# A change to a kernel

A Trainium2 kernel in raw Bass. Each change is traced through the code before it is run; then its result is given, and at the end why.

## The inputs

From the reference program:

~~~python
kernel_name = 'mk_macaron_d1_jaxref_r8_39ad1c'
~~~

The reference program's inputs, by name, type and shape:

~~~text
L0_attn_x: float32 [2, 1024, 128]
L0_attn_Wq: float32 [128, 128]
L0_attn_Wk: float32 [128, 128]
L0_attn_Wv: float32 [128, 128]
L0_attn_Wb: float32 [128, 4]
L0_attn_qc_w: float32 [128, 4]
L0_attn_kc_w: float32 [128, 4]
L0_attn_vc_w: float32 [128, 4]
L0_attn_fir_s: float32 [4, 32, 3]
L0_attn_fir_l: float32 [4, 32, 31]
L0_attn_gW1: float32 [640, 64]
L0_attn_gb1: float32 [64]
L0_attn_gW2: float32 [64, 4]
L0_attn_gb2: float32 [4]
L0_attn_temp: float32 [4]
L0_attn_eps_floor: float32 [4, 4]
L0_attn_onorm_w: float32 [32]
L0_attn_Wo: float32 [128, 128]
L0_ffn_gate_w: float32 [128, 8]
L0_ffn_gate_b: float32 [8]
L0_ffn_w1: float32 [8, 128, 512]
L0_ffn_b1: float32 [8, 512]
L0_ffn_w2: float32 [8, 512, 128]
L0_ffn_b2: float32 [8, 128]
~~~

## The kernel

This version passes the check below. Parts that the changes do not touch are left out, as marked.

~~~python
from contextlib import ExitStack
import concourse.bass as bass
from concourse import mybir
F32 = mybir.dt.float32
I32 = mybir.dt.int32
ALU = mybir.AluOpType
ACT = mybir.ActivationFunctionType
AX = mybir.AxisListType
P = 128
BANK = 512
LN_EPS = 1e-5
class Steps:
    def __init__(self, sem):
        self.sem, self.n = sem, 0
class Chain:
    def __init__(self, eng, steps):
        self.eng, self.steps, self.sem = eng, steps, steps.sem
    @property
    def n(self):
        return self.steps.n
    def link(self, ins):
        self.steps.n += 1
        ins.then_inc(self.sem, 1)
        return ins
    def wait(self):
        self.eng.wait_ge(self.sem, self.n)
    def step(self, ins):
        self.link(ins)
        self.wait()
def moe_ffn(nc, rep, cst, mem, banks, NT, NE, F):
    D = P
    FC = F // P
    MAXT = NT + NE - 1
    groups = [(g, min(4, MAXT - g)) for g in range(0, MAXT, 4)]
    X, b1T, a = mem["X"], mem["b1T"], mem["a"]
    XN, XNT = mem["XN"], mem["XNT"]
    xsort, ysort = mem["xsort"][rep], mem["ysort"]
    NB = 4
    HEAD = MAXT % NB + NB
    ident, before, ones, gw, gb = cst["ident"], cst["before"], cst["ones"], cst["gw"], cst["gb"]
    with ExitStack() as ctx:
        def sb(name, shape, dt=F32):
            return ctx.enter_context(nc.sbuf_tensor(f"{name}_{rep}", shape, dt))
        def sem(name):
            return ctx.enter_context(nc.semaphore(f"{name}_{rep}"))
# ... lines 46 to 49 left out
        stats = sb("stats", [P, NT, 6])
# ... lines 51 to 54 left out
        ex = sb("ex", [P, NT, NE])
        pb = sb("pb", [P, NT, NE])
        onehot = sb("onehot", [P, NT, NE])
        mx = sb("mx", [P, NT])
# ... lines 59 to 86 left out
        Y = sb("Y", [P, MAXT, D])
        G = sb("G", [P, NT, D])
# ... lines 89 to 113 left out
        NC = NT // 4
        def each_tile(eng, body):
            for t in range(HEAD):
                body(t, t % NB)
            with eng.Fori(HEAD, MAXT - 2 * NB + 1, NB) as i:
                for k in range(NB):
                    body(i + k, (HEAD + k) % NB)
            for t in range(MAXT - NB, MAXT):
                body(t, t % NB)
        def before_tile(t, n):
            return isinstance(t, int) and t < n
        def exists(t):
            return not isinstance(t, int) or t < MAXT
        with nc.Block() as block:
            @block.sync
            def _(sp):
                sp.dma_start(W1[:], a["L0_ffn_w1"].rearrange("e d f -> d e f")).then_inc(weights_in, 16)
                sp.dma_start(W2[:], a["L0_ffn_w2"].rearrange("e (j f) d -> f e j d", f=P)).then_inc(weights_in, 16)
                sp.dma_start(b2bc[:], a["L0_ffn_b2"].partition_broadcast(P)).then_inc(weights_in, 16)
                sp.wait_ge(scattered, 16 * NT)
                for c, (g, n) in enumerate(groups):
                    sp.dma_start(xs[:, g:g + n, :], xsort[g * P:(g + n) * P, :].rearrange("(t p) d -> p t d", p=P))\
                      .then_inc(x_loaded[c], 16)
                sp.wait_ge(y_stored, 16 * MAXT)
                for c in range(NC):
                    sp.dma_start(G[:, c * 4:(c + 1) * 4, :], ysort[c * 4 * P:(c + 1) * 4 * P, :].rearrange("(t p) d -> p t d", p=P))\
                      .then_inc(gathered[c], 16)
# ... lines 141 to 183 left out
                def up(t, s):
                    pe.wait_ge(w1_staged, t + 1)
                    if not before_tile(t, 2):
                        pe.wait_ge(h_ready, FC * t - FC)
                    for j in range(FC):
                        mm = pe.matmul(pH[s % 2][:, j * P:(j + 1) * P], w1s[:, s, j * P:(j + 1) * P],
                                       xT[:, bass.ds(t, 1), :], start=True, stop=True)
                    mm.then_inc(h_psum, 1)
                def tile_products(t, s):
                    if exists(t + 1):
                        up(t + 1, (s + 1) % NB)
                    e = pe.value_load(etile[0:1, bass.ds(t, 1)], min_val=0, max_val=NE - 1)
                    pe.wait_ge(h_ready, FC * t + FC)
                    if not before_tile(t, 2):
                        pe.wait_ge(y_ready, t - 1)
                    for j in range(FC):
                        mm = pe.matmul(pY[s % 2][:, 0:D], hT[:, s % 2, j, :], W2[:, bass.ds(e, 1), j, :],
                                       start=(j == 0), stop=(j == FC - 1))
                    mm.then_inc(y_psum, 1)
# ... lines 203 to 211 left out
                def gelu(t, s):
                    act.wait_ge(h_psum, t + 1)
                    if not before_tile(t, 2):
                        act.wait_ge(y_psum, t - 1)
                    for j in range(FC):
                        act.activation(hT[:, s % 2, j, :], pH[s % 2][:, j * P:(j + 1) * P], ACT.Gelu,
                                       bias=b1s[:, s, j:j + 1]).then_inc(h_ready, 1)
                each_tile(act, gelu)
            @block.vector
            def _(ve):
# ... lines 222 to 233 left out
                def ebc(ap):
                    return ap.unsqueeze(2).to_broadcast([P, NT, NE])
# ... lines 236 to 255 left out
                C = cum[:, 1:1 + NE * NT].rearrange("p (e t) -> p e t", t=NT)
# ... lines 257 to 276 left out
                def stage(t, s):
                    e = ve.value_load(etile[0:1, bass.ds(t, 1)], min_val=0, max_val=NE - 1)
                    if not before_tile(t, NB):
                        ve.wait_ge(h_psum, t - NB + 1)
                        ve.wait_ge(h_ready, FC * t - FC * (NB - 1))
                    ve.tensor_copy(b1s[:, s, :], b1T[:, bass.ds(e, 1), :])
                    ve.tensor_copy(b2t[:, bass.ds(t, 1), :], b2bc[:, bass.ds(e, 1), :])
                    ve.tensor_copy(w1s[:, s, :], W1[:, bass.ds(e, 1), :]).then_inc(w1_staged, 1)
                def take_y(t, s):
                    ve.wait_ge(y_psum, t + 1)
                    ve.tensor_tensor(Y[:, bass.ds(t, 1), :], pY[s % 2][:, 0:D], b2t[:, bass.ds(t, 1), :], ALU.add).then_inc(y_ready, 1)
                def around(t, s):
                    if exists(t + NB - 1):
                        stage(t + NB - 1, (s + NB - 1) % NB)
                    if not before_tile(t, 1):
                        take_y(t - 1, (s + NB - 1) % NB)
# ... lines 293 to 323 left out
def attn_project(nc, cst, mem, banks, B, L, NH):
    NT, NG, TB = B * L // P, B * L // BANK, 4
    DK = P // NH
    X, XN, XNT = mem["X"], mem["XN"], mem["XNT"]
    QT, KT, KBT, K, KB, V, VB, VP = (mem[n] for n in ("QT", "KT", "KBT", "K", "KB", "V", "VB", "VP"))
    ident = cst["ident"]
    TAPS, PAD = cst["convw"].shape[2], VP.shape[2] - L
    with ExitStack() as ctx:
        def sb(name, shape, dt=F32):
            return ctx.enter_context(nc.sbuf_tensor(f"a_{name}", shape, dt))
        def sem(name):
            return ctx.enter_context(nc.semaphore(f"a_{name}"))
        ln = {"stats": sb("stats", [P, NT, 6]), "mv": sb("mv", [P, NT, 2]), "vare": sb("vare", [P, NT]), "rstd": sb("rstd", [P, NT])}
        PRE = [sb(f"PRE{w}", [P, B, TAPS - 1 + L]) for w in range(3)]
        CV = [sb(f"CV{w}", [P, B, L]) for w in range(3)]
        Q = sb("Q", [P, NT, P])
        SQ = [sb("SQ0", [P, NT, P]), XN]
# ... lines 341 to 443 left out
            def _(gp):
                layernorm(None, gp, X, XN, ln, None, var_ready, rstd_ready, xn_ready, cst["neghalf"], NT)
                gp.wait_ge(beta_ready, 1)
                gp.wait_ge(raw_taken, 3 * NG)
                gp.tensor_tensor(VB[:].rearrange("p t (h d) -> p (t h) d", h=NH), V[:].rearrange("p t (h d) -> p (t h) d", h=NH),
                                 beta[:].rearrange("p t h -> p (t h)").unsqueeze(2).to_broadcast([P, NT * NH, DK]), ALU.mult).then_inc(vb_ready, 1)
# ... lines 450 to 483 left out
                def bc(ap):
                    return ap.rearrange("p t h -> p (t h)").unsqueeze(2).to_broadcast([P, NT * NH, DK])
                def heads(ap):
                    return ap.rearrange("p t (h d) -> p (t h) d", h=NH)
# ... lines 488 to 491 left out
def attn_delta(nc, cst, mem, banks, B, L, NH):
    C = 32
    NT, TB, DK = B * L // P, 4, P // NH
    CT = P // C
    TH = NT // B
    NG = NT // TB
    QT, KT, KBT, K, KB, VB, VP = (mem[n] for n in ("QT", "KT", "KBT", "K", "KB", "VB", "VP"))
    FS, FL, DEL = (mem[n] for n in ("FS", "FL", "DEL"))
    PAD = VP.shape[2] - L
    NL = 4
    STEPS = NL * NG
    KL = cst["firl"].shape[1]
    POOL_TAPS = 16
    with ExitStack() as ctx:
        def sb(name, shape, dt=F32):
            return ctx.enter_context(nc.sbuf_tensor(f"d_{name}", shape, dt))
        def sem(name):
            return ctx.enter_context(nc.semaphore(f"d_{name}"))
        ATP = sb("ATP", [P, NG, BANK])
        TP = sb("TP", [P, NG, BANK])
        TMP = sb("TMP", [P, 2, BANK])
        TT = sb("TT", [P, 2, BANK])
        BD = sb("BD", [P, 4, TB * NH, P])
        WT = sb("WT", [P, NT * P])
        UT = sb("UT", [P, 2, BANK])
        U = sb("U", [P, NT, P])
        SB = sb("SB", [P, B, P])
        FLP = mem["XN"][:].rearrange("p (b t) c -> p b (t c)", b=B)
        TAP = sb("TAP", [P, L])
# ... lines 521 to 536 left out
        def spread_dst(slot, a):
            return BD[a * C:(a + 1) * C, slot, :, a * C:(a + 1) * C]
        def blocks(ap):
            return ap.rearrange("p (s n) -> p s n", n=C)
        def all_blocks(ap):
            return blocks(ap).unsqueeze(2).to_broadcast([P, TB * NH, CT, C])
        def product(pe, bank, lhs, slot):
            for t in range(TB):
                for a in range(NH):
                    mm = pe.matmul(bank[a * C:(a + 1) * C, t * P:(t + 1) * P], lhs(t, a), BD[:, slot, t * NH + a, :], start=True, stop=True)
            return mm
        def o_bank(b, t):
            return banks[4 + 2 * b + t % 2]
        with nc.Block() as block:
            @block.tensor
            def _(pe):
                for g in range(NG):
                    if g >= 2:
                        pe.wait_ge(at_ready, g - 1)
                    for t in range(TB):
                        for c in range(CT):
                            for h in range(NH):
                                rows, cols = slice(h * DK, (h + 1) * DK), slice((g * TB + t) * P + c * C, (g * TB + t) * P + (c + 1) * C)
                                mm = pe.matmul(banks[6 + g % 2][h * C:(h + 1) * C, t * P + c * C:t * P + (c + 1) * C],
                                               KT[rows, cols], KBT[rows, cols], start=True, stop=True)
                    mm.then_inc(at_psum, 1)
                def transposes(i):
                    pe.wait_ge(t_ready, i + 1)
                    if i >= 2:
                        pe.wait_ge(*((tt_ready, i - 1) if i - 2 < STEPS else (bd_ready, i - 1)))
                    for t in range(TB):
                        tr = pe.transpose(banks[2 + i % 2][:, t * P:(t + 1) * P], TP[:, i % NG, t * P:(t + 1) * P], cst["ident"][:])
                    tr.then_inc(tt_psum, 1)
                def second(i):
                    pe.wait_ge(z_ready, i + 1)
                    pe.wait_ge(tt_ready, i + 1)
                    if i >= 2:
                        pe.wait_ge(t_ready, NG + i - 1)
                    product(pe, banks[4 + i % 2], lambda t, a: TT[:, i % 2, t * P + a * C:t * P + (a + 1) * C], 2 + i % 2).then_inc(tz_psum, 1)
# ... lines 576 to 586 left out
                def u0(g):
                    pe.wait_ge(ut_ready, g + 1)
                    for t in range(TB):
                        tr = pe.transpose(banks[g % 2][:, t * P:(t + 1) * P], UT[:, g % 2, t * P:(t + 1) * P], cst["ident"][:])
                    tr.then_inc(u0_psum, 1)
                for g in range(NG):
                    i = STEPS + g
# ... lines 594 to 606 left out
                for g in range(NG):
                    for h in range(NH):
# ... lines 609 to 611 left out
                        for t in range(TB):
                            cols = slice((g * TB + t) * P, (g * TB + t + 1) * P)
                            mm = pe.matmul(banks[h][:, t * P:(t + 1) * P], KT[rows, cols], QT[rows, cols], start=True, stop=True)
                        mm.then_inc(m_psum, 1)
                pe.wait_ge(m_ready, NG * NH)
                pe.wait_ge(wt_ready, NG)
                pe.wait_ge(sb_zero, 1)
                def intra(b, t, h):
                    tile = b * TH + t
                    return pe.matmul(o_bank(b, t)[:, h * DK:(h + 1) * DK], BD[:, tile // TB, tile % TB * NH + h, :],
                                     U[:, tile, h * DK:(h + 1) * DK], start=False, stop=True, skip_group_check=True)
                for n in range(L // C):
                    c, t = n % CT, n // CT
                    rows = slice(c * C, (c + 1) * C)
                    for b in range(B):
                        cols = slice((b * TH + t) * P + c * C, (b * TH + t) * P + (c + 1) * C)
                        i = n * B + b
                        if n > 0:
                            pe.wait_ge(s_ready, i - B + 1)
                        pe.matmul(banks[b][rows, 0:P], WT[:, cols], SB[:, b, :], start=True, stop=True).then_inc(ws_psum, 1)
                        if c == 0 and t >= 2:
                            pe.wait_ge(o_taken, (t - 2) * B + b + 1)
                        pe.matmul(o_bank(b, t)[rows, 0:P], QT[:, cols], SB[:, b, :], start=True, stop=True)
                        if t > 0:
                            mm = intra(b, t - 1, c)
                            if c == CT - 1:
                                mm.then_inc(o_psum, 1)
                    for b in range(B):
                        tile, i = b * TH + t, n * B + b
                        pe.wait_ge(u_ready, i + 1)
                        pe.matmul(banks[2 + b][:, 0:P], K[rows, tile, :], U[rows, tile, :], start=(n == 0),
                                  stop=(n == L // C - 1), skip_group_check=True).then_inc(s_psum, 1)
                for b in range(B):
                    for h in range(NH):
                        mm = intra(b, TH - 1, h)
                    mm.then_inc(o_psum, 1)
            @block.scalar
            def _(act):
                for g in range(NG):
                    act.wait_ge(at_psum, g + 1)
                    act.activation(ATP[:, g, :], banks[6 + g % 2][:], ACT.Copy, scale=-1.0).then_inc(at_ready, 1)
                act.wait_ge(bd_zero, 1)
                for i in range(STEPS):
# ... lines 655 to 661 left out
                    if i >= 2:
                        act.wait_ge(tz_psum, i - 1)
                    act.activation(TT[:, i % 2, :], banks[2 + i % 2][:], ACT.Copy).then_inc(tt_ready, 1)
                for g in range(NG):
                    i = STEPS + g
# ... lines 667 to 674 left out
                    act.wait_ge(wt_psum, g + 1)
                    act.activation(WT[:, g * BANK:(g + 1) * BANK], banks[7][:], ACT.Copy).then_inc(wt_ready, 1)
                for t in range(TH):
                    for b in range(B):
                        act.wait_ge(o_psum, t * B + b + 1)
                        act.activation(DEL[:, b * TH + t, :], o_bank(b, t)[:, 0:P], ACT.Copy).then_inc(o_taken, 1)
            @block.gpsimd
            def _(gp):
# ... lines 683 to 686 left out
                for k in range(POOL_TAPS):
                    for b in range(B):
                        lag = KL - 1 - k
                        src, coef = VP[:, b, PAD - lag:PAD - lag + L], f[:, k:k + 1].to_broadcast([P, L])
                        if n > 0:
                            gp.wait_ge(pool_fir, n)
                        gp.tensor_tensor(FLP[:, b, :] if k == 0 else TAP[:], src, coef, ALU.mult).then_inc(pool_fir, 1)
                        n += 1
                        if k > 0:
# ... lines 696 to 699 left out
            def _(ve):
# ... lines 701 to 704 left out
                def fir(count):
                    for dst, f, first, k in taps[done[0]:done[0] + count]:
                        for b in range(B):
                            lag = f.shape[1] - 1 - k
                            src = VP[:, b, PAD - lag:PAD - lag + L]
                            if k == first:
                                ve.tensor_scalar(dst[:, b, :], src, f[:, k:k + 1], None, ALU.mult).then_inc(fir_step, 1)
                            else:
                                ve.wait_ge(fir_step, B * done[0] + b - B + 1)
                                ve.scalar_tensor_tensor(dst[:, b, :], src, f[:, k:k + 1], dst[:, b, :], ALU.mult, ALU.add).then_inc(fir_step, 1)
                        done[0] += 1
                def stacked(ap):
                    return ap.unsqueeze(1).to_broadcast([P, TB * CT, C])
                for g in range(NG):
# ... lines 719 to 725 left out
                def add(i):
                    ve.wait_ge(tz_psum, i + 1)
                    ve.wait_ge(t_ready, i + 1)
                    ve.tensor_tensor(TP[:, i % NG, :], TP[:, i % NG, :], banks[4 + i % 2][:], ALU.add).then_inc(t_ready, 1)
# ... lines 730 to 738 left out
                def take_u0(g):
                    ve.wait_ge(u0_psum, g + 1)
                    ve.tensor_copy(U[:, g * TB:(g + 1) * TB, :], banks[g % 2][:].rearrange("p (t c) -> p t c", c=P)).then_inc(u0_ready, 1)
# ... lines 742 to 749 left out
                for g in range(NG):
                    for h in range(NH):
                        ve.wait_ge(m_psum, g * NH + h + 1)
                        ve.tensor_tensor(BD[:, g, :, :].rearrange("p (t h) c -> p t h c", h=NH)[:, :, h, :], banks[h][:].rearrange("p (t c) -> p t c", c=P),
                                         cst["mmask"][:].unsqueeze(1).to_broadcast([P, TB, P]), ALU.mult).then_inc(m_ready, 1)
                ve.wait_ge(u0_ready, NG)
                for n in range(L // C):
# ... lines 757 to 772 left out
def attn_mix(nc, cst, mem, banks, B, L, NH):
    NT, NG, TB, DK = B * L // P, B * L // BANK, 4, P // NH
    NB, NP = 4, NH // 2
    X, XNT, V, VP, FS, FL, DEL = (mem[n] for n in ("X", "XNT", "V", "VP", "FS", "FL", "DEL"))
    PAD = VP.shape[2] - L
    R = 2 * NB * NH
    ident = cst["ident"]
    with ExitStack() as ctx:
        def sb(name, shape, dt=F32):
            return ctx.enter_context(nc.sbuf_tensor(f"m_{name}", shape, dt))
        def sem(name):
            return ctx.enter_context(nc.semaphore(f"m_{name}"))
        FSt, FLt = sb("FSt", [P, NT, P]), sb("FLt", [P, NT, P])
        DELT = sb("DELT", [P, NT * P])
        SQ = sb("SQ", [P, 2, NB, TB, P])
        SQM = sb("SQM", [P, TB, P])
        ms = sb("ms", [P, NT, NB, NH])
        ST = sb("ST", [P, NT, 2, NB, NH])
        STT = sb("STT", [R, NT * P])
        G = sb("G", [P, 2, NP, BANK])
        lg = sb("lg", [P, NT, NH, NB])
        mx = sb("mx", [P, NT, NH])
        ex = sb("ex", [P, NT, NH, NB])
        MIX = sb("MIX", [P, NT, P])
        TMP = sb("TMP", [P, TB, P])
        PM = sb("PM", [P, 2, TB, P])
        PT = sb("PT", [P, TB, P])
        os_ = sb("os", [P, NT, NH])
        ro = sb("ro", [P, NT, NH])
        OT = sb("OT", [P, 2, BANK])
        pool_step = sem("pool_step")
        tr_psum, tr_taken = sem("tr_psum"), sem("tr_taken")
        sq_ready, sq_read = sem("sq_ready"), sem("sq_read")
        ms_ready, rms_ready = sem("ms_ready"), sem("rms_ready")
        st_psum, st_taken = sem("st_psum"), sem("st_taken")
        gate_psum, gelu_ready = sem("gate_psum"), sem("gelu_ready")
        logit_psum, logit_read = sem("logit_psum"), sem("logit_read")
# ... lines 810 to 813 left out
        oT_psum, oT_taken = sem("oT_psum"), sem("oT_taken")
        out_psum, x_added = sem("out_psum"), sem("x_added")
        tok = [FSt, FLt, DEL, V]
        def by_chan(br, c):
            b, o = c * BANK // L, c * BANK % L
            if br == 2:
                return DELT[:, c * BANK:(c + 1) * BANK]
            if br == 3:
                return VP[:, b, PAD + o:PAD + o + BANK]
            return (FS, FL)[br][:, b, o:o + BANK]
        def tiles(c):
            return slice(c * TB, (c + 1) * TB)
        with nc.Block() as block:
            @block.tensor
            def _(pe):
                def branches(c):
                    for br in range(3):
                        i = c * 3 + br
                        if i >= 2:
                            pe.wait_ge(tr_taken, i - 1)
                        for t in range(TB):
                            n = c * TB + t
                            src = DEL[:, n, :] if br == 2 else (FS, FL)[br][:, n * P // L, n * P % L:n * P % L + P]
                            tr = pe.transpose(banks[i % 2][:, t * P:(t + 1) * P], src, ident[:])
                        tr.then_inc(tr_psum, 1)
                def stats(c):
                    pe.wait_ge(rms_ready, c + 1)
                    if c > 0:
                        pe.wait_ge(st_taken, c)
                    for t in range(TB):
                        tr = pe.transpose(banks[2][0:R, t * P:(t + 1) * P], ST[:, c * TB + t, :, :, :].rearrange("p k b h -> p (k b h)"), ident[:])
                    tr.then_inc(st_psum, 1)
                def gate(c):
                    cols = slice(c * BANK, (c + 1) * BANK)
                    pe.wait_ge(tr_taken, 3 * c + 3)
                    for hp in range(NP):
                        i = c * NP + hp
                        bank = banks[4 + i % 4]
                        if i >= 4:
                            pe.wait_ge(gelu_ready, i - 3)
                        pe.matmul(bank[:], cst["w1x"][:], XNT[:, cols], start=True, stop=False)
                        for br in range(NB):
                            pe.matmul(bank[:], cst["wbr"][:, br, hp, :], by_chan(br, c), start=False, stop=False)
                        pe.wait_ge(st_taken, c + 1)
                        pe.matmul(bank[:], cst["wst"][:, hp, :], STT[:, cols], start=False, stop=True).then_inc(gate_psum, 1)
                def logits(c):
                    pe.wait_ge(gelu_ready, (c + 1) * NP)
                    if c >= 1:
                        pe.wait_ge(logit_read, c)
                    if c >= 2:
                        pe.wait_ge(x_added, c - 1)
                    for t in range(TB):
                        for hp in range(NP):
                            o = t * NH * NB + hp * 2 * NB
                            mm = pe.matmul(banks[3][:, o:o + 2 * NB], G[:, c % 2, hp, t * P:(t + 1) * P], cst["w2bd"][:], start=True, stop=True)
                    mm.then_inc(logit_psum, 1)
                def output(c):
                    pe.wait_ge(o_ready, c + 1)
                    pe.wait_ge(st_taken, NG)
                    if c > 0:
                        pe.wait_ge(oT_taken, c)
                    for t in range(TB):
                        tr = pe.transpose(banks[2][:, t * P:(t + 1) * P], MIX[:, c * TB + t, :], ident[:])
                    tr.then_inc(oT_psum, 1)
                    pe.wait_ge(oT_taken, c + 1)
                    pe.wait_ge(logit_read, min(c + 2, NG))
                    if c > 0:
                        pe.wait_ge(x_added, c)
                    for t in range(TB):
                        mm = pe.matmul(banks[3][:, t * P:(t + 1) * P], OT[:, c % 2, t * P:(t + 1) * P], cst["wo"][:], start=True, stop=True)
                    mm.then_inc(out_psum, 1)
                branches(0)
                branches(1)
                stats(0)
                gate(0)
                for c in range(1, NG):
                    if c + 1 < NG:
                        branches(c + 1)
                    stats(c)
                    gate(c)
                    if c < NG - 1:
                        logits(c - 1)
                for c in range(NG - 2):
                    output(c)
                    logits(c + NG - 2)
                output(NG - 2)
                output(NG - 1)
            @block.scalar
            def _(act):
                dst = [FSt[:].rearrange("p t c -> p (t c)"), FLt[:].rearrange("p t c -> p (t c)"), DELT[:]]
                def branches(c):
                    for k, br in enumerate((2, 3, 0, 1)):
                        if br < 2:
                            i = c * 3 + br
                            act.wait_ge(tr_psum, i + 1)
                            act.activation(dst[br][:, c * BANK:(c + 1) * BANK], banks[i % 2][:], ACT.Copy).then_inc(tr_taken, 1)
                            act.wait_ge(tr_taken, i + 1)
                        if c >= 2:
                            act.wait_ge(sq_read, (c - 2) * NB + k + 1)
                        act.activation(SQ[:, c % 2, k, :, :], tok[br][:, tiles(c), :], ACT.Square).then_inc(sq_ready, 1)
                    i = c * 3 + 2
                    act.wait_ge(tr_psum, i + 1)
                    act.activation(dst[2][:, c * BANK:(c + 1) * BANK], banks[i % 2][:], ACT.Copy).then_inc(tr_taken, 1)
                def stats(c):
                    act.wait_ge(ms_ready, c + 1)
                    act.activation(ST[:, tiles(c), 0, :, :].rearrange("p t b h -> p t (b h)"), ms[:, tiles(c), :, :].rearrange("p t b h -> p t (b h)"),
                                   ACT.Sqrt).then_inc(rms_ready, 1)
                    act.wait_ge(st_psum, c + 1)
                    act.activation(STT[:, c * BANK:(c + 1) * BANK], banks[2][0:R, :], ACT.Copy).then_inc(st_taken, 1)
                def gelu(c):
                    if c >= 2:
                        act.wait_ge(logit_psum, c - 1)
                    for hp in range(NP):
                        i = c * NP + hp
                        act.wait_ge(gate_psum, i + 1)
                        act.activation(G[:, c % 2, hp, :], banks[4 + i % 4][:], ACT.Gelu, bias=cst["gb1"][:, 0:1]).then_inc(gelu_ready, 1)
                def exp(c):
                    act.wait_ge(shifted, c + 1)
                    act.activation(ex[:, tiles(c), :, :], lg[:, tiles(c), :, :], ACT.Exp).then_inc(exp_done, 1)
                def mix_square(c):
                    act.wait_ge(mix_ready, c + 1)
                    if c > 0:
                        act.wait_ge(os_ready, c)
                    act.activation(SQM[:], MIX[:, tiles(c), :], ACT.Square).then_inc(mixsq_ready, 1)
                def output(c):
                    act.wait_ge(oT_psum, c + 1)
                    if c >= 2:
                        act.wait_ge(out_psum, c - 1)
                    act.activation(OT[:, c % 2, :], banks[2][:], ACT.Copy).then_inc(oT_taken, 1)
                branches(0)
                branches(1)
                stats(0)
                branches(2)
                stats(1)
                gelu(0)
                branches(3)
                exp(0)
                stats(2)
                gelu(1)
                mix_square(0)
                stats(3)
                gelu(2)
                exp(1)
                mix_square(1)
                output(0)
                gelu(3)
                exp(2)
                mix_square(2)
                output(1)
                exp(3)
                mix_square(3)
                output(2)
                output(3)
            def h3(ap):
                return ap.rearrange("p t (h d) -> p (t h) d", h=NH)
            def weight(c, br):
                return ex[:, tiles(c), :, :].rearrange("p t h b -> p (t h) b")[:, :, br:br + 1].to_broadcast([P, TB * NH, DK])
            @block.gpsimd
            def _(gp):
                ch = Chain(gp, Steps(pool_step))
                for c in range(NG):
# ... lines 975 to 983 left out
                    gp.tensor_tensor(ro[:, tiles(c), :], os_[:, tiles(c), :],
                                     cst["neghalf"][:, 0:1].to_broadcast([P, TB * NH]).rearrange("p (t h) -> p t h", t=TB), ALU.pow).then_inc(ro_ready, 1)
            @block.vector
            def _(ve):
                ch = Chain(ve, cst["dve_steps"])
                def stats(c):
                    for k, br in enumerate((2, 3, 0, 1)):
                        if br < 2:
                            ve.wait_ge(tr_taken, c * 3 + br + 1)
                        ve.tensor_reduce(ST[:, tiles(c), 1, br, :], tok[br][:, tiles(c), :].rearrange("p t (h d) -> p t h d", h=NH), AX.X, ALU.max)
                        ve.wait_ge(sq_ready, c * NB + k + 1)
                        ve.tensor_reduce(ms[:, tiles(c), br, :], SQ[:, c % 2, k, :, :].rearrange("p t (h d) -> p t h d", h=NH), AX.X, ALU.add).then_inc(sq_read, 1)
                    ve.wait_ge(sq_read, (c + 1) * NB)
                    m = ms[:, tiles(c), :, :].rearrange("p t b h -> p (t b h)")
                    ve.tensor_scalar(m, m, 1.0 / DK, 1e-8, ALU.mult, ALU.max).then_inc(ms_ready, 1)
                flat = [P, TB * NH, NB]
                def mix(c):
                    l = lg[:, tiles(c), :, :].rearrange("p t h b -> p (t h) b")
                    e = ex[:, tiles(c), :, :].rearrange("p t h b -> p (t h) b")
                    m = mx[:, tiles(c), :].rearrange("p t h -> p (t h)")
                    def by_row(ap):
                        return ap.unsqueeze(2).to_broadcast(flat)
                    ve.wait_ge(logit_psum, c + 1)
                    ve.tensor_tensor(l, banks[3][:, 0:TB * NH * NB].rearrange("p (r b) -> p r b", b=NB),
                                     cst["gb2"][:].unsqueeze(1).to_broadcast(flat), ALU.add).then_inc(logit_read, 1)
                    ve.wait_ge(logit_read, c + 1)
                    ch.step(ve.tensor_tensor(lg[:, tiles(c), :, :], lg[:, tiles(c), :, :],
                                             cst["rtemp"][:].unsqueeze(1).unsqueeze(3).to_broadcast([P, TB, NH, NB]), ALU.mult))
                    ch.step(ve.tensor_reduce(m, l, AX.X, ALU.max))
                    ve.tensor_tensor(l, l, by_row(m), ALU.subtract).then_inc(shifted, 1)
                    ve.wait_ge(exp_done, c + 1)
                    ch.step(ve.tensor_reduce(m, e, AX.X, ALU.add))
                    ch.step(ve.reciprocal(m, m))
                    ch.step(ve.tensor_tensor(e, e, by_row(m), ALU.mult))
                    fl = ex[:, tiles(c), :, :].rearrange("p t h b -> p t (h b)")
                    ch.step(ve.tensor_tensor(fl, fl, cst["floor"][:].rearrange("p h b -> p (h b)").unsqueeze(1).to_broadcast([P, TB, NH * NB]), ALU.max))
                    ch.step(ve.tensor_reduce(m, e, AX.X, ALU.add))
                    ch.step(ve.reciprocal(m, m))
                    ve.tensor_tensor(e, e, by_row(m), ALU.mult).then_inc(weights_ready, 1)
                    ve.wait_ge(weights_ready, c + 1)
                    M = MIX[:, tiles(c), :]
                    ve.tensor_tensor(h3(M), h3(FSt[:, tiles(c), :]), weight(c, 0), ALU.mult)
                    ch.step(ve.tensor_tensor(h3(TMP[:]), h3(FLt[:, tiles(c), :]), weight(c, 1), ALU.mult))
                    ch.step(ve.tensor_tensor(M, M, TMP[:], ALU.add))
                    ve.wait_ge(pool_mix, c + 1)
                    ve.tensor_tensor(M, M, PM[:, c % 2, :, :], ALU.add).then_inc(mix_ready, 1)
                    ve.wait_ge(mixsq_ready, c + 1)
                    o = os_[:, tiles(c), :].rearrange("p t h -> p (t h)")
                    ch.step(ve.tensor_reduce(o, h3(SQM[:]), AX.X, ALU.add))
                    ve.tensor_scalar(o, o, 1.0 / DK, 1e-5, ALU.mult, ALU.add).then_inc(os_ready, 1)
                def normalise(c):
                    ve.wait_ge(ro_ready, c + 1)
                    ve.wait_ge(mix_ready, c + 1)
                    M = MIX[:, tiles(c), :]
                    ve.tensor_tensor(h3(M), h3(M), ro[:, tiles(c), :].rearrange("p t h -> p (t h)").unsqueeze(2).to_broadcast([P, TB * NH, DK]), ALU.mult).then_inc(o_ready, 1)
                def add_x(c):
                    ve.wait_ge(out_psum, c + 1)
                    ve.tensor_tensor(X[:, tiles(c), :], X[:, tiles(c), :], banks[3][:].rearrange("p (t c) -> p t c", c=P), ALU.add).then_inc(x_added, 1)
                for c in range(NG - 1):
                    stats(c)
                for c in range(NG):
                    mix(c)
                    if c == 0:
                        stats(NG - 1)
                    else:
                        add_x(c - 1)
                    normalise(c)
                add_x(NG - 1)
def attn_consts(nc, cst, a, banks, NH, pad_zero):
    C, DK, NB, NP = 32, P // NH, 4, NH // 2
    HID = P
    U_ = a["L0_attn_gW1"].shape[1]
    with ExitStack() as ctx:
        def sb(name, shape, dt=F32):
            return ctx.enter_context(nc.sbuf_tensor(f"c_{name}", shape, dt))
        def sem(name):
            return ctx.enter_context(nc.semaphore(f"c_{name}"))
# ... lines 1061 to 1066 left out
        NLOAD = [0]
        with nc.Block() as block:
            @block.sync
            def _(sp):
                def ld(dst, src):
                    sp.dma_start(dst, src).then_inc(loaded, 16)
                    NLOAD[0] += 16
# ... lines 1074 to 1100 left out
            def _(gp):
                n = [0]
                def sel_(dst, src, op, base, pattern, cm, last=False):
                    gp.wait_ge(step, n[0])
                    gp.affine_select(out=dst, in_=src, compare_op=op, fill=0.0, base=base, pattern=pattern,
                                     channel_multiplier=cm).then_inc(step, 1)
                    n[0] += 1
# ... lines 1108 to 1135 left out
                gp.wait_ge(step, n[0])
                gp.tensor_copy(full[:, 1, :], cst["ident"][:]).then_inc(masks, 1)
            @block.vector
            def _(ve):
# ... lines 1140 to 1150 left out
                ve.tensor_scalar(cst["wo"][:], cst["wo"][:], onrep[:, 0:1], None, ALU.mult)
# ... lines 1152 to 1157 left out
            def _(pe):
                pe.wait_ge(masks, 1)
                pe.wait_ge(loaded, NLOAD[0])
                for i in range(2):
                    pe.matmul(banks[i][:], cst["blk"][:], wm[:].rearrange("p b n u -> p (b n u)")[:, i * BANK:(i + 1) * BANK], start=True, stop=True)
                for i in range(8):
                    w = (wr, wx)[i // NB]
                    mm = pe.matmul(banks[2][0:8 * NH, 0:NP * P], sel[:, i, :, :].rearrange("p b h -> p (b h)"),
                                   w[:, i % NB, :, :].rearrange("p n u -> p (n u)"), start=(i == 0), stop=(i == 7))
                mm.then_inc(ps, 1)
def program(nc, a):
    x, out = a["L0_attn_x"], a["out"]
    B, L, D = x.shape
    NT = B * L // P
    NE, _, F = a["L0_ffn_w1"].shape
    FC = F // P
    MAXT = NT + NE - 1
    NH = a["L0_attn_Wb"].shape[1]
    with ExitStack() as ctx:
        def sb(name, shape, dt=F32):
            return ctx.enter_context(nc.sbuf_tensor(name, shape, dt))
        def sem(name):
            return ctx.enter_context(nc.semaphore(name))
        banks = [ctx.enter_context(nc.psum_tensor(f"bank{i}", [P, BANK], F32)) for i in range(8)]
        X = sb("X", [P, NT, D])
        XN = sb("XN", [P, NT, D])
        XNT = sb("XNT", [P, NT * P])
        b1rows = sb("b1rows", [NE * FC, P])
        b1T = sb("b1T", [P, NE, FC])
        cst = {
            "dve_steps": Steps(sem("dve_step")),
            "ident": sb("ident", [P, P]), "before": sb("before", [P, P]), "ones": sb("ones", [P, P]),
            "gw": sb("gw", [P, NE]), "gb": sb("gb", [P, NE]), "neghalf": sb("neghalf", [P, 1]),
            "falling": sb("falling", [P, NE]), "tilestart": sb("tilestart", [P, NT]), "tileno": sb("tileno", [P, MAXT]),
            "blk": sb("blk", [P, P]), "mmask": sb("mmask", [P, P]),
# ... lines 1193 to 1199 left out
        xsort = [nc.dram_tensor(f"xsort{i}", (MAXT * P, D + 1), F32, kind="Internal").ap() for i in range(2)]
        ysort = nc.dram_tensor("ysort", ((NT + MAXT) * P, D), F32, kind="Internal").ap()
# ... lines 1202 to 1205 left out
        pad = start.enter_context(nc.sbuf_tensor("pad", [P, MAXT, D + 1], F32))
        with nc.Block() as block:
            @block.sync
            def _(sp):
                sp.dma_start(X[:], x.rearrange("b (n p) d -> p (b n) d", p=P)).then_inc(x_in, 16)
                sp.wait_ge(x_in, 16)
            @block.scalar
            def _(act):
                act.dma_start(b1rows[:], a["L0_ffn_b1"].rearrange("e (j f) -> (e j) f", f=P)).then_inc(small_in, 16)
                act.dma_start(cst["gw"][:], a["L0_ffn_gate_w"]).then_inc(small_in, 16)
                act.dma_start(cst["gb"][:], a["L0_ffn_gate_b"].partition_broadcast(P)).then_inc(small_in, 16)
                act.wait_ge(consts, 3)
                for i in range(2):
                    act.dma_start(xsort[i].rearrange("(t p) d -> p t d", p=P), pad[:]).then_inc(pad_zero, 16)
                act.wait_ge(b1_psum, 1)
                act.activation(b1T[:].rearrange("p e j -> p (e j)"), banks[7][:, 0:NE * FC], ACT.Copy)
            @block.gpsimd
            def _(gp):
                gp.memset(cst["ident"][:], 0.0).then_inc(pool_step, 1)
                gp.memset(pad[:], 0.0).then_inc(pool_step, 1)
                gp.memset(cst["ones"][:], 1.0).then_inc(pool_step, 1)
# ... lines 1227 to 1231 left out
                gp.affine_select(out=cst["ident"][:], in_=cst["ident"][:], compare_op=ALU.not_equal, fill=1.0,
                                 base=0, pattern=[[-1, P]], channel_multiplier=1).then_inc(consts, 1)
                gp.iota(pad[:, :, D], [[P, MAXT]], base=NT * P, channel_multiplier=1, allow_small_or_imprecise_dtypes=True).then_inc(consts, 1)
                gp.affine_select(out=cst["before"][:], in_=cst["ones"][:], compare_op=ALU.is_gt, fill=0.0,
                                 base=0, pattern=[[1, P]], channel_multiplier=-1).then_inc(consts, 1)
            @block.tensor
            def _(pe):
                pe.wait_ge(small_in, 48)
                pe.wait_ge(consts, 3)
                pe.transpose(banks[7][:, 0:NE * FC], b1rows[:], cst["ident"][0:NE * FC, 0:NE * FC]).then_inc(b1_psum, 1)
        attn_consts(nc, cst, a, banks, NH, pad_zero)
        start.close()
        moe_ffn(nc, 0, cst, mem, banks, NT, NE, F)
        with ExitStack() as attn:
            PAD = a["L0_attn_fir_l"].shape[2] - 1
            def ab(name, shape):
                mem[name] = attn.enter_context(nc.sbuf_tensor(name, shape, F32))
# ... lines 1249 to 1253 left out
            with ExitStack() as delta:
                def db(name, shape):
                    mem[name] = delta.enter_context(nc.sbuf_tensor(name, shape, F32))
# ... lines 1257 to 1266 left out
            def _(sp):
                sp.dma_start(out.rearrange("b (n p) d -> p (b n) d", p=P), X[:]).then_inc(stored, 16)
                sp.wait_ge(stored, 16)
_INS = ['L0_attn_x', 'L0_attn_Wq', 'L0_attn_Wk', 'L0_attn_Wv', 'L0_attn_Wb', 'L0_attn_qc_w', 'L0_attn_kc_w',
# ... lines 1271 to 1273 left out
def kernel(**inputs):
# ... lines 1275 to 1279 left out
    for name in _INS:
        v = np.ascontiguousarray(inputs[name])
        arrays["in_" + name] = v
        aps[name] = nc.dram_tensor("in_" + name, v.shape, mybir.dt.from_np(v.dtype), kind="ExternalInput").ap()
    aps["out"] = nc.dram_tensor("out_0", inputs['L0_attn_x'].shape, F32, kind="ExternalOutput").ap()
# ... lines 1285 to 1288 left out
~~~

## The check

Each version is built for the chip and then run in the instruction-level simulator with its race detector on. The run must end, and the outputs must be finite and agree with the reference within bounds. A version can fail by a data race, a semaphore race, a deadlock, NaN or inf, wrong values, a read of memory that it has not written, or a refusal by the build. The simulator fills memory that was never written with NaN and refuses most reads of bytes that still belong to an earlier tile.

## Change 1, to the kernel above

~~~diff
--- before.py
+++ after.py
@@ -847,6 +847,8 @@
                     cols = slice(c * BANK, (c + 1) * BANK)
                     pe.wait_ge(tr_taken, 3 * c + 3)
                     for hp in range(NP):
+                        if hp == 1 and c > 0:
+                            logits(c - 1)
                         i = c * NP + hp
                         bank = banks[4 + i % 4]
                         if i >= 4:
@@ -860,8 +862,6 @@
                     pe.wait_ge(gelu_ready, (c + 1) * NP)
                     if c >= 1:
                         pe.wait_ge(logit_read, c)
-                    if c >= 2:
-                        pe.wait_ge(x_added, c - 1)
                     for t in range(TB):
                         for hp in range(NP):
                             o = t * NH * NB + hp * 2 * NB
@@ -869,33 +869,28 @@
                     mm.then_inc(logit_psum, 1)
                 def output(c):
                     pe.wait_ge(o_ready, c + 1)
-                    pe.wait_ge(st_taken, NG)
+                    pe.wait_ge(tr_taken, 3 * NG)
                     if c > 0:
                         pe.wait_ge(oT_taken, c)
                     for t in range(TB):
-                        tr = pe.transpose(banks[2][:, t * P:(t + 1) * P], MIX[:, c * TB + t, :], ident[:])
+                        tr = pe.transpose(banks[1][:, t * P:(t + 1) * P], MIX[:, c * TB + t, :], ident[:])
                     tr.then_inc(oT_psum, 1)
                     pe.wait_ge(oT_taken, c + 1)
-                    pe.wait_ge(logit_read, min(c + 2, NG))
                     if c > 0:
                         pe.wait_ge(x_added, c)
                     for t in range(TB):
-                        mm = pe.matmul(banks[3][:, t * P:(t + 1) * P], OT[:, c % 2, t * P:(t + 1) * P], cst["wo"][:], start=True, stop=True)
+                        mm = pe.matmul(banks[0][:, t * P:(t + 1) * P], OT[:, c % 2, t * P:(t + 1) * P], cst["wo"][:], start=True, stop=True)
                     mm.then_inc(out_psum, 1)
-                branches(0)
-                branches(1)
-                stats(0)
-                gate(0)
-                for c in range(1, NG):
-                    if c + 1 < NG:
-                        branches(c + 1)
+                for c in range(NG - 1):
+                    branches(c)
+                for c in range(NG):
                     stats(c)
                     gate(c)
-                    if c < NG - 1:
-                        logits(c - 1)
-                for c in range(NG - 2):
-                    output(c)
-                    logits(c + NG - 2)
+                    if c == 0:
+                        branches(NG - 1)
+                    if c >= 2:
+                        output(c - 2)
+                logits(NG - 1)
                 output(NG - 2)
                 output(NG - 1)
             @block.scalar
@@ -939,30 +934,30 @@
                     act.wait_ge(oT_psum, c + 1)
                     if c >= 2:
                         act.wait_ge(out_psum, c - 1)
-                    act.activation(OT[:, c % 2, :], banks[2][:], ACT.Copy).then_inc(oT_taken, 1)
+                    act.activation(OT[:, c % 2, :], banks[1][:], ACT.Copy).then_inc(oT_taken, 1)
                 branches(0)
                 branches(1)
+                branches(2)
                 stats(0)
-                branches(2)
-                stats(1)
                 gelu(0)
                 branches(3)
+                stats(1)
                 exp(0)
                 stats(2)
                 gelu(1)
+                exp(1)
                 mix_square(0)
                 stats(3)
                 gelu(2)
-                exp(1)
+                output(0)
+                exp(2)
                 mix_square(1)
-                output(0)
                 gelu(3)
-                exp(2)
-                mix_square(2)
                 output(1)
                 exp(3)
+                mix_square(2)
+                output(2)
                 mix_square(3)
-                output(2)
                 output(3)
             def h3(ap):
                 return ap.rearrange("p t (h d) -> p (t h) d", h=NH)
@@ -997,12 +992,11 @@
                     m = ms[:, tiles(c), :, :].rearrange("p t b h -> p (t b h)")
                     ve.tensor_scalar(m, m, 1.0 / DK, 1e-8, ALU.mult, ALU.max).then_inc(ms_ready, 1)
                 flat = [P, TB * NH, NB]
-                def mix(c):
+                def by_row(ap):
+                    return ap.unsqueeze(2).to_broadcast(flat)
+                def logits(c):
                     l = lg[:, tiles(c), :, :].rearrange("p t h b -> p (t h) b")
-                    e = ex[:, tiles(c), :, :].rearrange("p t h b -> p (t h) b")
                     m = mx[:, tiles(c), :].rearrange("p t h -> p (t h)")
-                    def by_row(ap):
-                        return ap.unsqueeze(2).to_broadcast(flat)
                     ve.wait_ge(logit_psum, c + 1)
                     ve.tensor_tensor(l, banks[3][:, 0:TB * NH * NB].rearrange("p (r b) -> p r b", b=NB),
                                      cst["gb2"][:].unsqueeze(1).to_broadcast(flat), ALU.add).then_inc(logit_read, 1)
@@ -1011,6 +1005,9 @@
                                              cst["rtemp"][:].unsqueeze(1).unsqueeze(3).to_broadcast([P, TB, NH, NB]), ALU.mult))
                     ch.step(ve.tensor_reduce(m, l, AX.X, ALU.max))
                     ve.tensor_tensor(l, l, by_row(m), ALU.subtract).then_inc(shifted, 1)
+                def mix(c):
+                    e = ex[:, tiles(c), :, :].rearrange("p t h b -> p (t h) b")
+                    m = mx[:, tiles(c), :].rearrange("p t h -> p (t h)")
                     ve.wait_ge(exp_done, c + 1)
                     ch.step(ve.tensor_reduce(m, e, AX.X, ALU.add))
                     ch.step(ve.reciprocal(m, m))
@@ -1027,6 +1024,7 @@
                     ch.step(ve.tensor_tensor(M, M, TMP[:], ALU.add))
                     ve.wait_ge(pool_mix, c + 1)
                     ve.tensor_tensor(M, M, PM[:, c % 2, :, :], ALU.add).then_inc(mix_ready, 1)
+                def mean_square(c):
                     ve.wait_ge(mixsq_ready, c + 1)
                     o = os_[:, tiles(c), :].rearrange("p t h -> p (t h)")
                     ch.step(ve.tensor_reduce(o, h3(SQM[:]), AX.X, ALU.add))
@@ -1041,13 +1039,19 @@
                     ve.tensor_tensor(X[:, tiles(c), :], X[:, tiles(c), :], banks[3][:].rearrange("p (t c) -> p t c", c=P), ALU.add).then_inc(x_added, 1)
                 for c in range(NG - 1):
                     stats(c)
-                for c in range(NG):
-                    mix(c)
-                    if c == 0:
-                        stats(NG - 1)
-                    else:
-                        add_x(c - 1)
-                    normalise(c)
+                logits(0)
+                stats(NG - 1)
+                for c in range(NG + 1):
+                    if c < NG:
+                        mix(c)
+                    if c >= 2:
+                        add_x(c - 2)
+                    if c >= 1:
+                        normalise(c - 1)
+                    if c + 1 < NG:
+                        logits(c + 1)
+                    if c < NG:
+                        mean_square(c)
                 add_x(NG - 1)
 def attn_consts(nc, cst, a, banks, NH, pad_zero):
     C, DK, NB, NP = 32, P // NH, 4, NH // 2
~~~

### Trace

1. The diff, hunk by hunk.
- PE `gate`: `logits(c - 1)` is issued inside it at `hp == 1` when c > 0. It touches bank 3, `gelu_ready`, `logit_read`, `logit_psum`.
- PE `logits`: the wait `x_added, c - 1` is removed.
- PE `output`: the transpose goes from bank 2 to bank 1, the product from bank 3 to bank 0. The wait `st_taken, NG` becomes `tr_taken, 3 * NG`, and the wait on `logit_read, min(c + 2, NG)` goes.
- PE schedule: branches 0 to 2 first, then per c `stats`, `gate`, branches(NG-1) at c = 0, `output(c - 2)` from c = 2, and at the end `logits(NG - 1)` and the last two outputs.
- ACT `output`: it reads bank 1. The ACT schedule is reordered.
- DVE: `mix` is split into `logits`, `mix` and `mean_square`, with the helper `by_row` moved out.
- DVE schedule: a loop over NG + 1 trips, with `add_x(c - 2)` and `normalise(c - 1)`.

2. Sizes. BD is filled by `a * C` with C = 32 for a < NH across 128 partitions, so NH = 4, NP = 2, DK = 32. The ACT list runs `stats(0)` to `stats(3)` and `branches(3)`, so NG = 4. `logits` writes TB*NH*NB = 64 columns of bank 3.

3. PE `logits` inside `gate`. `def logits` comes after `def gate`, but the name is bound before the first call. Does the nested call break an accumulation in a bank? It sits before the `start=True` matmul of bank `4 + i % 4`, and it writes bank 3 only, so no group is cut. At c = 1 it waits `gelu_ready` 2, which needs ACT `gelu(0)`, which needs `gate_psum` 2 from gate(0). That closes.

4. Bank 1 and bank 0 in `output`. Could the transpose land on a branch transpose that ACT has not yet copied? Branch i uses bank i % 2, and i runs to 11. `pe.wait_ge(tr_taken, 3 * NG)` waits for 12 copies, which are all of them. For c > 0, `oT_taken, c` protects bank 1 from the earlier output. That line closes it.

5. Who reads bank 0? PE writes `banks[0][:, t * P:(t + 1) * P]` and then increments `out_psum`. The only consumer is `add_x`, printed as unchanged context: `banks[3][:].rearrange("p (t c) -> p t c", c=P)`. Thus X would receive 64 columns of logits and stale columns of bank 3 instead of the projection. Is this read also a race with PE `logits`? add_x(0) is at DVE trip 2, after mix(2), which waits `exp_done` 3 and so follows PE logits(2). PE logits(3) follows output(1), which waits `x_added` 1. add_x(1) comes after mix(3), hence after PE logits(3). The accesses are ordered, so this is a fault of values, if it is reached.

6. First trips of the three queues. PE issues branches 0, 1, 2; the last waits `tr_taken` 7 for i = 8. ACT runs branches(0) to (2); branches(2) waits `sq_read` 1 to 4, which DVE stats(0) supplies. ACT `stats(0)` waits `ms_ready` 1 and gives `rms_ready` 1. PE stats(0) gives `st_psum` 1, and ACT gives `st_taken` 1. PE gate(0) gives `gate_psum` 2, and ACT gelu(0) gives `gelu_ready` 2. PE branches(3) (i = 9 to 11) waits `tr_taken` 8, 9, 10; nine copies exist, and ACT branches(3) supplies the rest. No cycle here.

7. Trip c = 1. ACT stats(1) finds `ms_ready` 2 and waits `st_psum` 2; PE stats(1) waits `rms_ready` 2 and `st_taken` 1, both available. PE gate(1) issues logits(0), giving `logit_psum` 1. DVE logits(0) gives `shifted` 1, DVE stats(3) finds `sq_ready` 16, and ACT exp(0) gives `exp_done` 1.

8. Trip c = 2, first part. ACT `stats(2)` gives `rms_ready` 3 and waits `st_psum` 3; PE stats(2) supplies it. ACT gelu(1) gives `gelu_ready` 4, so PE logits(1) inside gate(2) runs after `logit_read` 1. gate(2) i = 4 and 5 need `gelu_ready` 1 and 2. `gate_psum` reaches 6. DVE mix(0), logits(1), then ACT exp(1) and mix_square(0), then DVE mean_square(0) and mix(1), as far as the printed lines tell. The start of the gpsimd loop is left out; its printed tail gives `ro_ready`.

9. Trip c = 2, `output(0)` on PE. In order it does: wait `o_ready` 1, wait `tr_taken` 12, transposes to bank 1, `oT_psum` 1, then `pe.wait_ge(oT_taken, c + 1)`, which is `oT_taken` 1. Which ACT instruction raises it? Only `act.activation(OT[:, c % 2, :], banks[1][:], ACT.Copy).then_inc(oT_taken, 1)` in ACT output(0).

10. Where is ACT output(0)? The new ACT list reads: gelu(1), exp(1), mix_square(0), stats(3), gelu(2), output(0). ACT stats(3) does `rms_ready` 4 and then `act.wait_ge(st_psum, c + 1)`, which is `st_psum` 4. Who raises it to 4? Only PE `stats`, once a call: stats(0), (1), (2) have given 3. PE stats(3) is issued at c = 3, after `output(c - 2)` of c = 2 in program order.

11. Can either side get past? PE holds at `oT_taken` 1 within output(0), with stats(3) behind it in the same stream. ACT holds at `st_psum` 4 within stats(3), with output(0) behind it in the same stream. The Trainium skill states that each engine has its own instruction stream and that the engines synchronise only through semaphores; it allows PE only to pull weight loads ahead, so the st_psum transposes do not overtake the wait. No other instruction increments either semaphore. In the old schedule PE issued all four stats before output(0), so this crossing is new. The cycle closes whatever the timing.

12. Remaining places. DVE then stops at mix(2) or earlier, as `exp_done` 3 is behind ACT output(0). add_x(0) is never reached, so the bank 3 misread does not show. Does anything before the stall race? `SQM` is guarded by `os_ready` and `mixsq_ready`. `lg`, `mx`, `ex` and `MIX` are per-c slices. Bank 3 is overwritten by logits(1) only after `logit_read` 1. Bank 2 now serves only stats, with `st_taken, c`. Bank 4 is refilled after `gelu_ready` 1. None shows an unordered pair.

13. Weighing. Two faults stand: the wait cycle of PE output(0) against ACT stats(3), and `add_x` reading bank 3 while the product lies in bank 0. The cycle holds on every schedule and is met before the first add_x, so the run is expected to stop for ever with PE on `oT_taken` 1 and ACT on `st_psum` 4.

Verdict before the run: it deadlocks (chance of passing: 2 in 100).

### Result

The version deadlocked.

~~~text
DeadlockException: Deadlock detected!
simulate(): machine quiescent with 35 timeline(s) still parked — deadlock:
  core 0 I-5223: parked on SemWait { wait: SyncWait { sync_type: semaphore, id: 217, ant_name: Some("m_oT_taken"), wait_mode: sem_ge_imm, wait_value: Some(1), wait_reg: None }, receive_overhead_ns: 29 }
  core 0 I-5396: parked on SemWait { wait: SyncWait { sync_type: semaphore, id: 201, ant_name: Some("m_st_psum"), wait_mode: sem_ge_imm, wait_value: Some(4), wait_reg: None }, receive_overhead_ns: 8 }
  core 0 I-5447: parked on SemWait { wait: SyncWait { sync_type: semaphore, id: 213, ant_name: Some("m_os_ready"), wait_mode: sem_ge_imm, wait_value: Some(2), wait_reg: None }, receive_overhead_ns: 35 }
  core 0 I-5600: parked on SemWait { wait: SyncWait { sync_type: semaphore, id: 205, ant_name: Some("m_logit_psum"), wait_mode: sem_ge_imm, wait_value: Some(3), wait_reg: None }, receive_overhead_ns: 7 }
[cut]
~~~

## Trying a fix

Steps 9 to 11 found this cycle: PE `output(0)` parks on `m_oT_taken` 1, ACT `stats(3)` on `m_st_psum` 4. Issuing ACT `stats(3)` after `output(0)` matches PE's new order. Step 5's bank 3 read in `add_x` also needs bank 0.

~~~diff
--- before.py
+++ after.py
@@ -948,7 +948,7 @@
                 exp(1)
                 mix_square(0)
-                stats(3)
                 gelu(2)
                 output(0)
+                stats(3)
                 exp(2)
                 mix_square(1)
@@ -1037,5 +1037,5 @@
                 def add_x(c):
                     ve.wait_ge(out_psum, c + 1)
-                    ve.tensor_tensor(X[:, tiles(c), :], X[:, tiles(c), :], banks[3][:].rearrange("p (t c) -> p t c", c=P), ALU.add).then_inc(x_added, 1)
+                    ve.tensor_tensor(X[:, tiles(c), :], X[:, tiles(c), :], banks[0][:].rearrange("p (t c) -> p t c", c=P), ALU.add).then_inc(x_added, 1)
                 for c in range(NG - 1):
                     stats(c)
~~~

ACT `gelu(2)` needs only `gate_psum` 6 and `logit_psum` 1, so `output(0)` can answer PE before `stats(3)`. The later exchanges then close: `gelu(3)` precedes `output(1)`, and `exp(3)` and `mix_square(2)` precede `output(2)`. Bank 0 is guarded by `tr_taken` 12, `out_psum` and `x_added`. The remaining risk is a hidden wait in the left-out gpsimd lines or a race that the stall concealed; both look unlikely. Chance of passing: 92 in 100.

The patched version passed the check.

The run confirms that both hunks together pass in the simulator; the patched version was not run on a chip. Moving ACT `stats(3)` behind `output(0)` cures the cycle. The other place to mend is PE, by issuing `stats(3)` ahead of `output(0)`; by the printed code that closes too. The bank 0 hunk is right by the code, yet no run tested it alone.

## Why change 1 failed

The deciding rule comes from the code and the Trainium skill's architecture page: each engine has its own instruction stream, and they meet only through semaphores, so two crossed waits never end. A chip would hang too. Before the change, PE issued all four `stats` calls before its first `output`. For the second fault, `add_x` must read the bank that PE `output` writes; formerly both used bank 3.

The trace in hindsight. The forecast was right. Steps 9 to 11 decided it. Step 12 left the place of the DVE stall open, "at mix(2) or earlier"; the `m_logit_psum` 3 wait settles it at `logits(2)` in trip 1. Step 8 rested in part on the left-out start of the gpsimd loop. The bank 3 read of step 5 follows from the code and is gone in the patched version, but its wrong sum was not run.

To carry over. When a software pipeline is reordered on several engines, write the new per-engine call lists side by side and check that each blocking handshake inside one call, such as `oT_taken` in `output`, is answered by a call that the other engine reaches without needing anything issued behind that wait.
